# A change to a kernel

A Trainium2 kernel in raw Bass. Each change is traced through the code before it is run; then its result is given, and at the end why.

## The inputs

From the reference program:

~~~python
kernel_name = 'mk_adaln_attn_ffn_d1_seqx_r8_ba4d8b'
~~~

The reference program's inputs, by name, type and shape:

~~~text
x: float32 [8, 128, 512]
itok_B_0_23: int32 [8]
itok_B_4_50: int32 [8]
L0_cond_W: float32 [512, 512]
L0_cond_b: float32 [512]
L0_cond_lora_As: float32 [32, 512, 16]
L0_cond_lora_Bs: float32 [32, 16, 512]
L0_attn_scales_q: float32 [4, 4096]
L0_attn_scales_k: float32 [4, 1024]
L0_attn_scales_v: float32 [4, 1024]
L0_attn_scales_o: float32 [32, 512]
L0_attn_qw_q: int32 [512, 4096]
L0_attn_qw_k: int32 [512, 1024]
L0_attn_qw_v: int32 [512, 1024]
L0_attn_qw_o: int32 [4096, 512]
L0_cond2_A: float32 [64, 512, 16]
L0_cond2_B: float32 [64, 16, 512]
L0_ffn_gamma: float32 [512]
L0_ffn_beta: float32 [512]
L0_ffn_w1: float32 [512, 512]
L0_ffn_b1: float32 [512]
L0_ffn_w3: float32 [512, 512]
L0_ffn_b3: float32 [512]
~~~

## The kernel

This version passes the check below. Parts that the changes do not touch are left out, as marked.

~~~python
import concourse.bass as bass
from concourse import mybir
from contextlib import ExitStack
import numpy as np
F32 = mybir.dt.float32
F32R = mybir.dt.float32r
BF16 = mybir.dt.bfloat16
I32 = mybir.dt.int32
ALU = mybir.AluOpType
ACT = mybir.ActivationFunctionType
AX = mybir.AxisListType
P = 128
B = 8
D = 512
T = B * P
C = D // P
NH, NKV = 32, 8
REP = NH // NKV
R = 16
HALF = T // 2
HB = B // 2
ZERO = 8.0
SCALE = float(1.0 / np.sqrt(np.float32(P)))
MASKED = -3.0e38
MAGIC = 12582912.0
QMAX = 127.0
EPS = 1e-5
TINY = 1e-8
K_ID, K_COS, K_SIN, K_TRI, K_ONE, K_BLK = 0, P, 2 * P, 3 * P, 4 * P, 5 * P
K_MAG, K_END = K_BLK + B, K_BLK + B + 1
def shape_constants():
    t = np.zeros((P, K_END), np.float32)
    t[:, K_ID:K_ID + P] = np.eye(P, dtype=np.float32)
    inv = (np.float32(1.0) / np.power(np.float32(10000.0), np.arange(0, P, 2, dtype=np.float32) / np.float32(P)))
    ang = (np.arange(P, dtype=np.float32)[None, :] * inv.astype(np.float32)[:, None]).astype(np.float32)
    t[:, K_COS:K_COS + P] = np.concatenate([np.cos(ang), np.cos(ang)], 0)
    t[:, K_SIN:K_SIN + P] = np.concatenate([-np.sin(ang), np.sin(ang)], 0)
    t[:, K_TRI:K_TRI + P] = np.where(np.arange(P)[:, None] >= np.arange(P)[None, :], 0.0, MASKED)
    t[:, K_ONE:K_ONE + P] = 1.0
    t[:, K_BLK:K_BLK + B] = np.arange(P)[:, None] // R == np.arange(B)[None, :]
    t[:, K_MAG] = MAGIC
    return t
def build(nc, x, ids_a, ids_b, W, bias, lora_a, lora_b, sc_q, sc_k, sc_v, sc_o, qw_q, qw_k, qw_v, qw_o,
          low_a, low_b, gamma, beta, w1, b1, w3, b3, out):
    const_dram = nc.inline_tensor(shape_constants(), name="shape_constants").ap()
    ctx = ExitStack()
    with ctx:
        ctx.enter_context(nc.allow_non_contiguous_dma(reason="a bias of 512 values, one per partition"))
        def sb(name, shape, dt=F32):
            return ctx.enter_context(nc.sbuf_tensor(name, shape, dt))
        def sem(name):
            return ctx.enter_context(nc.semaphore(name))
        consts = sb("consts", [P, K_END])
        ident, ones = consts[:, K_ID:K_ID + P], consts[:, K_ONE:K_ONE + P]
        cos, sin = consts[:, K_COS:K_COS + P], consts[:, K_SIN:K_SIN + P]
        low_mask = consts[:, K_BLK:K_BLK + B]
        magic = consts[:, K_MAG:K_MAG + 1]
        ident_b = sb("ident_b", [P, P], BF16)
        tri_b = sb("tri_b", [P, P], BF16)
        lora_mask = sb("lora_mask", [P, B])
        accT = sb("accT", [P, C, T])
        h_hi = sb("h_hi", [P, C, T], F32R)
        h_lo = sb("h_lo", [P, C, T], F32R)
        ctx_hi = sb("ctx_hi", [P, 2, T], F32R)
        ctx_lo = sb("ctx_lo", [P, 2, T], F32R)
        wkv_i = sb("wkv_i", [P, 2, C, P], I32)
        wkv = sb("wkv", [P, 2, C, P], F32R)
        wq_i = sb("wq_i", [P, C, REP * P], I32)
        wq = sb("wq", [P, 2, C, P], F32R)
        wo_i = sb("wo_i", [P, 2, D], I32)
        wo = sb("wo", [P, 2, D], F32R)
        stage = sb("stage", [P, 4, HALF])
        kT = sb("kT", [P, T])
        qT = sb("qT", [P, 2, T])
        v_now = sb("v_now", [P, B, P])
        raw_q = sb("raw_q", [P, 2, HALF])
        raw_k = sb("raw_k", [P, 2, HALF])
        raw_v = sb("raw_v", [P, 2, HALF])
        swap_q = sb("swap_q", [P, 2, HALF])
        swap_k = sb("swap_k", [P, 2, HALF])
        rope_c = sb("rope_c", [P, 2, HALF])
        rope_s = sb("rope_s", [P, 2, HALF])
        probs = sb("probs", [P, 2, 2, HALF])
        probsT = sb("probsT", [P, 2, HALF])
        so_cols = sb("so_cols", [P, NH, C])
        so_now = sb("so_now", [P, 2, C])
        sc_cols = sb("sc_cols", [P, NH + 2 * NKV, C])
        sc_now = sb("sc_now", [P, 4, C])
        negmax = sb("negmax", [P, 2, HB])
        rowsum = sb("rowsum", [P, 2, HB])
        rowinv = sb("rowinv", [P, 2, HB])
        bias_col = sb("bias_col", [P, C])
        ffT = sb("ffT", [P, 2, C, D], BF16)
        ff_scale = sb("ff_scale", [P, 2, C])
        ff_inv = sb("ff_inv", [P, 2, C])
        ff_row = sb("ff_row", [P, 2, D])
        rows = sb("rows", [P, 4, D])
        w_q = sb("w_q", [P, 4, D], BF16)
        y_qT = sb("y_qT", [P, 2, 2, C, P], BF16)
        WT = sb("WT", [P, C, D])
        low_bT = sb("low_bT", [P, C, P])
        low_aT = sb("low_aT", [P, D])
        v_flat = v_now[:, :, :].rearrange("p b n -> p (b n)")
        eight = [stage[:, b, :] for b in range(4)] + [raw_v[:, 0, :], raw_v[:, 1, :], v_flat[:, 0:D], v_flat[:, D:2 * D]]
        x_nat = eight
        W_nat = [raw_q[:, 0, :], raw_q[:, 1, :], raw_k[:, 0, :], raw_k[:, 1, :]]
        lA = qT[:, 0, 0:C * P].rearrange("p (c n) -> p c n", c=C)
        lB = qT[:, 0, C * P:C * P + D]
        nA = qT[:, 1, 0:C * P].rearrange("p (c n) -> p c n", c=C)
        nB = qT[:, 1, C * P:C * P + D]
        uT = kT[:, :]
        w_nat = [probs[:, i, j, :] for i in range(2) for j in range(2)] + [swap_q[:, 0, :], swap_q[:, 1, :], swap_k[:, 0, :], swap_k[:, 1, :]]
        w_rounded = [w_q[:, k, :] for k in range(4)] + [y_qT[:, m, k, :, :].rearrange("p c n -> p (c n)") for m in range(2) for k in range(2)]
        diag = probsT[:, :, :]
        sc_nat = rope_c[:, 0, :]
        so_nat = rope_c[0:NH, 1, :]
        low_h = kT[:, :]
        q_flat = qT[:, :, :].rearrange("p a (b i) -> p (a b) i", i=D)
        y_ln = eight
        resid = [q_flat[:, b, :] for b in range(4)] + [WT[:, b, :] for b in range(4)]
        y_tmp, y_h, y_g, y_out = (raw_q, raw_k), rope_c, rope_s, probsT
        y_q = w_q[:, :, :].rearrange("p (m s) n -> p m s n", m=2)
        ids = sb("ids", [1, 2, B], I32)
        stats = sb("stats", [P, B, 6])
        moments = sb("moments", [P, B, 2])
        var = sb("var", [P, B])
        std = sb("std", [P, B])
        rstd = sb("rstd", [P, 3, B])
        y_max = sb("y_max", [P, 2, B])
        y_scale = sb("y_scale", [P, 2, B])
        y_inv = sb("y_inv", [P, 2, B])
        pair = [ctx.enter_context(nc.psum_tensor(f"pair{n}", [P, 2, HALF], F32)) for n in range(3)]
        flow = [ctx.enter_context(nc.psum_tensor(f"flow{n}", [P, HALF], F32)) for n in range(2)]
# ... lines 134 to 142 left out
        d_out = [sem("d_out0"), sem("d_out1")]
        consts_made, dve_own = sem("consts_made"), sem("dve_own")
        xT_done, xT_act, xT_dve = sem("xT_done"), sem("xT_act"), sem("xT_dve")
        WT_done, WT_act, WT_dve = sem("WT_done"), sem("WT_act"), sem("WT_dve")
# ... lines 147 to 151 left out
        lowT_done, lowT_kept = sem("lowT_done"), sem("lowT_kept")
        early_proj, early_first, early_added = sem("early_proj"), sem("early_first"), sem("early_added")
        early_swap_q, early_swap_k = sem("early_swap_q"), sem("early_swap_k")
        early_cos, early_sin, early_scales = sem("early_cos"), sem("early_sin"), sem("early_scales")
        step_done, act_drained, dve_drained = sem("step_done"), sem("act_drained"), sem("dve_drained")
        swapped_q, swapped_k = sem("swapped_q"), sem("swapped_k")
        q_cos, q_sin, q_roped = sem("q_cos"), sem("q_sin"), sem("q_roped")
        k_cos, k_sin, k_roped = sem("k_cos"), sem("k_sin"), sem("k_roped")
        wk_made, wv_made, wq_made, wo_made = sem("wk_made"), sem("wv_made"), sem("wq_made"), sem("wo_made")
        q_scale_set, k_scale_set, v_scale_set = sem("q_scale_set"), sem("k_scale_set"), sem("v_scale_set")
        vT_done, v_kept = sem("vT_done"), sem("v_kept")
        scores_done, negmax_done = sem("scores_done"), sem("negmax_done")
        exp_done, inv_done, probs_done = sem("exp_done"), sem("inv_done"), sem("probs_done")
        probsT_done, probsT_kept = sem("probsT_done"), sem("probsT_kept")
        pv_done, ctx_kept, ctx_split = sem("pv_done"), sem("ctx_kept"), sem("ctx_split")
        so_set, mask_made, table_set = sem("so_set"), sem("mask_made"), sem("table_set")
        lowh_done, lowh_kept, low_done = sem("lowh_done"), sem("lowh_kept"), sem("low_done")
        var_done, std_done, ln_done = sem("var_done"), sem("std_done"), sem("ln_done")
        resT_done, res_kept = sem("resT_done"), sem("res_kept")
        top_found = [sem("y1_top_found"), sem("y2_top_found")]
        rounded = [sem("y1_rounded"), sem("y2_rounded")]
        clipped = [sem("y1_clipped"), sem("y2_clipped")]
        yq_made = [sem("y1q_made"), sem("y2q_made")]
        yT_done = [sem("y1T_done"), sem("y2T_done")]
        yT_kept = [sem("y1T_kept"), sem("y2T_kept")]
        ff_done = [sem("ff1_done"), sem("ff2_done")]
        ff_scaled = [sem("ff1_scaled"), sem("ff2_scaled")]
        b1_added, gelu_done = sem("b1_added"), sem("gelu_done")
        res_half, out_made = sem("res_half"), sem("out_made")
        Q, K, V, O = "q", "k", "v", "o"
        PERIOD = [[(Q, 0), (O, 1), (Q, 1), (Q, 2), (Q, 3), (K, 0), (O, 2), (O, 3), (K, 1), (O, 0)],
# ... lines 183 to 185 left out
        STEPS = [(h, s) for h in range(REP) for s in PERIOD[h]]
        SKIPPED = 3
        def present(h, s, first, last):
            if first and h == 0 and s[0] == O and s[1] > 0:
                return False
            return not (last and (s[0] in (K, V) or s[0] == Q and h >= 2))
        def by_act(s):
            return s[0] != O and s[1] == 0
        def pair_of(h, s, last=False):
            if last and h >= 2:
                return 1 - s[1] % 2 if s[1] else 1
            at = STEPS.index((h, s))
            return at % 3 if at < len(STEPS) - 1 else 1
        ACT_GROUP = sum(by_act(s) for _, s in STEPS)
        DVE_GROUP = len(STEPS) - ACT_GROUP
        def steps_by(g, h, s, first, last):
            if h < 0:
                return len(STEPS) * g - SKIPPED - len(PERIOD[h]) + PERIOD[h].index(s) + 1
            done = [t for t in STEPS if present(*t, first, last)].index((h, s)) + 1
            return done if first else len(STEPS) * g + (done - SKIPPED)
        def drains_by(g, h, s, first, last):
            act = by_act(s)
            if h < 0:
                later = [t for t in PERIOD[h][PERIOD[h].index(s) + 1:] if by_act(t) == act]
                return ACT_GROUP * g - len(later) if act else DVE_GROUP * g - (SKIPPED + len(later))
            mine = [t for t in STEPS if present(*t, first, last) and by_act(t[1]) == act]
            done = mine.index((h, s)) + 1
            if first:
                return done
            return ACT_GROUP * g + done if act else DVE_GROUP * g + (done - SKIPPED)
        def before_on_pair(h, s, first, last):
            here = [t for t in STEPS if present(*t, first, last)]
            earlier = [t for t in here[:here.index((h, s))] if pair_of(*t, last) == pair_of(h, s, last)]
            if earlier:
                return earlier[-1]
            if first:
                return None
            return [(t[0] - REP, t[1]) for t in STEPS if pair_of(*t) == pair_of(h, s, last)][-1]
        STEPS_LOOP = steps_by(NKV - 1, REP - 1, (O, 0), False, True)
        DRAINS_LOOP = drains_by(NKV - 1, REP - 1, (O, 0), False, True)
        Q_PAIRS = [pair[0], pair[1], pair[2], pair[0]]
        V_PAIRS = [pair[1], pair[2], pair[0], pair[1]]
        TAIL_PAIR = {1: 0, 2: 2, 3: 1}
        def score_bank(f, last_head):
            return pair[2][:, f, :] if last_head else flow[f][:, :]
        def over_groups(eng, body):
            body(0, True, False)
            with eng.Fori(1, NKV - 1) as g:
                body(g, False, False)
            body(NKV - 1, False, True)
        def wait(eng, s, n):
            if not isinstance(n, int) or n > 0:
                eng.wait_ge(s, n)
        half = [slice(0, HALF), slice(HALF, T)]
        def linear_bank(k):
            return banks[k]
        def raw(kind):
            return {K: raw_k, V: raw_v}.get(kind, raw_q)
        def early_home(kind, f):
            return raw_v[:, 1, :] if kind == Q and f else raw(kind)[:, f, :]
        def flat(ap):
            return ap.rearrange("p f n -> p (f n)")
        def scale_slot(kind, n=0):
            return {K: 2, V: 3}.get(kind, n % 2)
        def seq(b):
            return slice(b * P, (b + 1) * P)
        def per_seq(ap):
            return ap.rearrange("p (b n) -> p b n", b=HB)
        def on_each_seq(table):
            return table.unsqueeze(1).broadcast_to([P, HB, P])
        block = ctx.enter_context(nc.Block())
        @block.sync
        def _(sp):
# ... lines 259 to 267 left out
            def load_kv(g):
                wait(sp, wk_made, g)
                wait(sp, wv_made, g)
                for j, (w, landed) in enumerate(((qw_k, d_wk), (qw_v, d_wv))):
                    sp.dma_start(wkv_i[:, j, :, :], w[:, bass.ds(g * P, P)].rearrange("(c p) n -> p c n", p=P)).then_inc(landed, 16)
            def load_q(g):
                wait(sp, wq_made, REP * g)
                sp.dma_start(wq_i[:, :, :], qw_q[:, bass.ds(g * REP * P, REP * P)].rearrange("(c p) n -> p c n", p=P)).then_inc(d_wq, 16)
            def load_output(g, h):
                m = REP * g + h
                wait(sp, wo_made, m - 1)
                sp.dma_start(wo_i[:, h % 2, :], qw_o[bass.ds(m * P, P), :]).then_inc(d_wo[h % 2], 16)
            load_kv(0)
# ... lines 281 to 289 left out
            def swap_half(kind, u, f, *before):
                into, done = (swap_k, early_swap_k) if kind == K else (swap_q, early_swap_q)
                for w in before:
                    sp.wait_ge(*w)
                sp.wait_ge(early_added, 3 * u + 3)
                for a, b in ((0, P // 2), (P // 2, 0)):
                    sp.dma_start(into[a:a + P // 2, f, :], early_home(kind, f)[b:b + P // 2, :]).then_inc(done, 16)
            def swap(into, source, done):
                for a, b in ((0, P // 2), (P // 2, 0)):
                    sp.dma_start(into[a:a + P // 2, :, :], source[b:b + P // 2, :, :]).then_inc(done, 16)
# ... lines 300 to 308 left out
            swap(swap_q, raw_q, swapped_q)
            def body(g, first, last, loads=True):
                for h in range(REP):
                    n = REP * g + h
# ... lines 313 to 316 left out
                    if present(h, (Q, 3), first, last):
                        sp.wait_ge(dve_drained, drains_by(g, h, (Q, 3), first, last))
                        wait(sp, q_sin, 2 * n + 2)
                        swap(swap_q, raw_q, swapped_q)
                    if h == 1 and not last:
# ... lines 322 to 337 left out
        def _(pool):
            for c in range(C):
                pool.dma_start(W_nat[c], W[seq(c), :]).then_inc(d_w[c], 16)
            pool.dma_start(sc_nat[:, 0:P], sc_q.rearrange("g (h n) -> (g h) n", n=P)).then_inc(d_sc, 16)
            for j, s in enumerate((sc_k, sc_v)):
# ... lines 343 to 346 left out
            def copy_scale(slot, column, made):
                pool.tensor_copy(sc_now[:, slot:slot + 1, :], sc_cols[:, bass.ds(column, 1), :]).then_inc(made, 1)
# ... lines 349 to 353 left out
            def early_part(table, source, into, f, done):
                pool.tensor_tensor(per_seq(into[:, f, :]), per_seq(source), on_each_seq(table), ALU.mult).then_inc(done, 1)
            def early_add(count, f, target, parts, done):
                pool.wait_ge(early_cos, count)
                pool.wait_ge(early_sin, count)
                pool.tensor_tensor(target[:, half[f]], parts[0][:, f, :], parts[1][:, f, :], ALU.add).then_inc(done, 1)
            for f in range(2):
                pool.wait_ge(early_added, 6 * f + 3)
# ... lines 362 to 374 left out
            def body(g, first, last):
                for h in range(REP):
                    n = REP * g + h
                    ahead = not (last and h == 3)
                    def q_part(table, source, into, ready, done, f):
                        pool.wait_ge(*ready)
                        wait(pool, q_roped, 2 * n + f + 1)
                        pool.tensor_tensor(per_seq(into[:, f, :]), per_seq(source[:, f, :]), on_each_seq(table), ALU.mult).then_inc(done, 1)
                    def q_cosine(f):
                        ready = (early_added, 15) if first and h == 0 else (dve_drained, drains_by(g, h - 1, (Q, 3), first, last))
                        q_part(cos, raw_q, rope_c, ready, q_cos, f)
                    def q_sine(f):
                        q_part(sin, swap_q, rope_s, (swapped_q, 32 * n + 32), q_sin, f)
                    def q_add(f):
                        pool.wait_ge(q_cos, 2 * n + f + 1)
                        pool.wait_ge(q_sin, 2 * n + f + 1)
                        pool.tensor_tensor(qT[:, (h + 1) % 2, half[f]], rope_c[:, f, :], rope_s[:, f, :], ALU.add).then_inc(q_roped, 1)
                    def k_cosine(f):
                        pool.wait_ge(swapped_k, 32 * g + 32)
                        pool.tensor_tensor(per_seq(raw_k[:, f, :]), per_seq(raw_k[:, f, :]), on_each_seq(cos), ALU.mult).then_inc(k_cos, 1)
                    def k_sine(f):
                        pool.wait_ge(swapped_k, 32 * g + 32)
                        pool.tensor_tensor(per_seq(swap_k[:, f, :]), per_seq(swap_k[:, f, :]), on_each_seq(sin), ALU.mult).then_inc(k_sin, 1)
                    def k_add(f):
                        pool.wait_ge(k_cos, 2 * g + f + 1)
                        pool.wait_ge(k_sin, 2 * g + f + 1)
                        pool.wait_ge(scores_done, 2 * n + f + 1)
                        pool.tensor_tensor(kT[:, half[f]], raw_k[:, f, :], swap_k[:, f, :], ALU.add).then_inc(k_roped, 1)
                    def normalise(f):
                        pool.wait_ge(inv_done, 2 * n + f + 1)
                        pr = per_seq(probs[:, 0, f, :])
                        pool.tensor_tensor(pr, pr, rowinv[:, f, :].unsqueeze(2).broadcast_to([P, HB, P]), ALU.mult).then_inc(probs_done, 1)
                    if h == 0 and not last:
                        copy_scale(2, NH + 1 + g, k_scale_set)
# ... lines 409 to 439 left out
            for i in range(B + 5):
                if 2 <= i < B + 2:
                    b = i - 2
                    pool.wait_ge(ff_scaled[0], b + 1)
                    pool.tensor_tensor(y_h[:, b % 2, :], y_h[:, b % 2, :], rows[:, 2, :], ALU.add).then_inc(b1_added, 1)
                if i < B:
                    pool.wait_ge(res_kept, i + 1)
                    pool.tensor_tensor(resid[i], resid[i], rows[:, 3, :], ALU.add).then_inc(res_half, 1)
                if i >= 5:
                    b = i - 5
                    pool.wait_ge(res_half, b + 1)
                    pool.wait_ge(ff_scaled[1], b + 1)
                    if b >= 2:
                        pool.wait_ge(d_out[b % 2], 16 * (b // 2))
                    pool.tensor_tensor(y_out[:, b % 2, :], probs[:, 0, b % 2, :], resid[b], ALU.add).then_inc(out_made, 1)
        @block.scalar
        def _(act):
            act.dma_start(consts[:, 0:P], const_dram[:, 0:P]).then_inc(d_const, 16)
            def load_x(f):
                for b in range(HB * f, HB * f + HB):
                    act.dma_start(x_nat[b], x[b, :, :]).then_inc(d_x[b], 16)
            load_x(0)
            act.dma_start(consts[:, P:K_END], const_dram[:, P:K_END]).then_inc(d_tables, 16)
            load_x(1)
            def load_ff(k):
                act.dma_start(w_nat[k], (w1, w3)[k // C][seq(k % C), :]).then_inc(d_ff[k], 16)
            for k in range(C):
                load_ff(k)
            act.wait_ge(d_const, 16)
            act.activation(std[:, 0:1], ident[:, 0:1], ACT.Exp).then_inc(table_set, 1)
            def keep_x(b, bank):
                act.wait_ge(xT_done, b + 1)
                act.activation(accT[:, :, seq(b)], bank.rearrange("p (c n) -> p c n", c=C), ACT.Copy).then_inc(xT_act, 1)
            for c in range(0, C, 2):
                keep_x(c, banks[c])
                act.wait_ge(WT_done, c + 1)
                act.activation(WT[:, :, seq(c)], banks[4 + c].rearrange("p (c n) -> p c n", c=C), ACT.Copy).then_inc(WT_act, 1)
            def keep_weights(k):
                m, oc = k // C, k % C
                act.wait_ge(ffT_done, k // 2 + 1)
                act.activation(ffT[:, m, :, oc * P:(oc + 2) * P].rearrange("p c (k n) -> p c k n", k=2),
                               banks[7 - k // 2 % 2].bitcast(BF16).rearrange("p (k c n) -> p c k n", k=2, c=C),
                               ACT.Copy).then_inc(ffT_kept, 1)
            def keep_upper(k):
                f, c = k // C, k % C
                act.wait_ge(lin_done, k + 1)
                act.activation(h_hi[:, c, half[f]], linear_bank(k), ACT.Identity, bias=bias_col[:, c:c + 1]).then_inc(hi_made, 1)
# ... lines 487 to 497 left out
            def dequant(dst, src, made):
                act.activation(dst, src, ACT.Copy, bias=-ZERO).then_inc(made, 1)
            def dequant_kv(g, j):
                landed, made = ((d_wk, wk_made), (d_wv, wv_made))[j]
                act.wait_ge(landed, 16 * g + 16)
                dequant(wkv[:, j, :, :], wkv_i[:, j, :, :], made)
            def dequant_q(g, slot):
                act.wait_ge(d_wq, 16 * g + 16)
                dequant(wq[:, slot % 2, :, :], wq_i[:, :, slot * P:(slot + 1) * P], wq_made)
            def early(kind, u, f, n=0):
                act.wait_ge(early_proj, 4 * u + 1)
                act.activation(early_home(kind, f), banks[0], ACT.Copy,
                               scale=sc_now[:, scale_slot(kind, n), 0:1]).then_inc(early_first, 1)
            def early_wide(kind, u, into, n=0):
                act.wait_ge(early_proj, 4 * u + 1)
                act.activation(flat(raw(kind)[:, :, :]), flat(into[:, :, :]), ACT.Copy,
                               scale=sc_now[:, scale_slot(kind, n), 0:1]).then_inc(early_first, 1)
            def exps(n, f, bank):
                act.wait_ge(negmax_done, 2 * n + f + 1)
                for b in range(HB):
                    e = act.activation(probs[:, 0, f, seq(b)], bank[:, seq(b)], ACT.Exp,
                                       bias=negmax[:, f, b:b + 1], accum_out=rowsum[:, f, b:b + 1])
                e.then_inc(exp_done, 1)
            dequant_kv(0, 0)
            dequant_q(0, 0)
            act.wait_ge(early_scales, 3)
            early(K, 0, 0)
            keep_upper(C)
            early(Q, 1, 0)
            keep_upper(C + 1)
            dequant_kv(0, 1)
            dequant_q(0, 1)
            keep_upper(C + 2)
            keep_upper(C + 3)
            for m in range(2):
                act.wait_ge(ffrow_done, m + 1)
# ... lines 534 to 548 left out
            for f in range(2):
                act.wait_ge(vT_done, f + 1)
                act.activation(v_now[:, HB * f:HB * f + HB, :], per_seq(banks[4 + f]), ACT.Copy).then_inc(v_kept, 1)
            def body(g, first, last):
                for h in range(REP):
                    n = REP * g + h
                    def drain_first(kind, n):
                        act.wait_ge(step_done, steps_by(g, h, (kind, 0), first, last))
                        act.activation(flat(raw(kind)[:, :, :]), flat(pair[pair_of(h, (kind, 0), last)][:, :, :]), ACT.Copy,
                                       scale=sc_now[:, scale_slot(kind, h), 0:1]).then_inc(act_drained, 1)
                    def keep_turned(f):
                        act.wait_ge(probsT_done, 2 * n + f + 1)
                        act.activation(probsT[:, f, :], flow[f][:, :], ACT.Copy).then_inc(probsT_kept, 1)
                    def keep_values(turned, f):
                        act.wait_ge(vT_done, 2 * turned + f + 1)
                        act.activation(v_now[:, HB * f:HB * f + HB, :], per_seq(flow[f][:, :]), ACT.Copy).then_inc(v_kept, 1)
                    def keep_upper_context(f):
                        act.wait_ge(pv_done, 2 * n + f + 1)
                        act.activation(ctx_hi[:, h % 2, half[f]], flow[f][:, :], ACT.Copy).then_inc(ctx_kept, 1)
                    act.wait_ge(d_wo[h % 2], 16 * (2 * g + h // 2 + 1))
                    if not (first and h < 2):
                        act.wait_ge(step_done, steps_by(g, h - 1, (O, 3), first, last))
                    dequant(wo[:, h % 2, :], wo_i[:, h % 2, :], wo_made)
                    if present(h, (Q, 0), first, last) and not (first and h == 0):
                        dequant_q(g + (h + 2) // REP, (h + 2) % REP)
                    if h == 0 and not first:
                        keep_values(g, 1)
                    exps(n, 0, score_bank(0, last and h == 3))
                    if present(h, (Q, 0), first, last):
                        act.wait_ge(q_scale_set, n + 1)
                        act.wait_ge(q_cos, 2 * n + 2)
                        act.wait_ge(swapped_q, 32 * n + 32)
                        drain_first(Q, n + 2)
                    exps(n, 1, score_bank(1, last and h == 3))
                    if h < 2 and not last:
                        dequant_kv(g + 1, h)
                    keep_turned(0)
                    if last:
                        keep_turned(1)
                        keep_upper_context(0)
                    else:
                        keep_upper_context(0)
                        keep_turned(1)
                    if h == 0 and not last:
                        act.wait_ge(k_scale_set, g + 1)
                        act.wait_ge(k_roped, 2 * g + 2)
                        drain_first(K, g + 1)
                    if h == 2 and not last:
                        act.wait_ge(v_scale_set, g + 1)
# ... lines 598 to 607 left out
            def keep_yT(m, b):
                act.wait_ge(yT_done[m], b + 1)
                act.activation(y_qT[:, m, b % 2, :, :],
                               banks[4 * m + b % 2][:, 0:C * P // 2].bitcast(BF16).rearrange("p (c n) -> p c n", c=C),
                               ACT.Copy).then_inc(yT_kept[m], 1)
            def round_rows(m, b, src):
                act.wait_ge(top_found[m], b + 1)
                if b >= 2:
                    act.wait_ge(yq_made[m], b - 1)
                act.activation(y_tmp[m][:, b % 2, :], src, ACT.Identity, bias=magic,
                               scale=y_inv[:, m, b:b + 1]).then_inc(rounded[m], 1)
            def take_magic(m, b):
                act.wait_ge(clipped[m], b + 1)
                if b >= 2:
                    act.wait_ge(yT_done[m], b - 1)
                act.activation(y_q[:, m, b % 2, :], y_tmp[m][:, b % 2, :], ACT.Copy, bias=-MAGIC).then_inc(yq_made[m], 1)
# ... lines 624 to 644 left out
        def _(dve):
            own = [0]
            def link(ins):
                own[0] += 1
                ins.then_inc(dve_own, 1)
                dve.wait_ge(dve_own, own[0])
            dve.wait_ge(d_const, 16)
            dve.tensor_copy(ident_b[:, :], ident).then_inc(consts_made, 1)
            def quantise_weights(k):
                m, c = k // C, k % C
                src, scale, inv = w_nat[k], ff_scale[:, m, c:c + 1], ff_inv[:, m, c:c + 1]
                dve.wait_ge(d_ff[k], 16)
                link(dve.tensor_reduce(inv, src, AX.X, ALU.max, apply_absolute_value=True))
                link(dve.tensor_scalar(scale, inv, 1.0 / QMAX, TINY, ALU.mult, ALU.max))
                link(dve.reciprocal(inv, scale))
                link(dve.tensor_scalar(src, src, inv, MAGIC, ALU.mult, ALU.add))
                link(dve.tensor_scalar(src, src, MAGIC + QMAX, MAGIC - QMAX, ALU.min, ALU.max))
                dve.tensor_scalar(w_rounded[k], src, MAGIC, None, ALU.subtract).then_inc(ffq_made, 1)
                dve.tensor_scalar(diag[:, m, seq(c)], ident, scale, None, ALU.mult).then_inc(diag_made, 1)
            def keep_x(b, bank):
                dve.wait_ge(xT_done, b + 1)
                dve.tensor_copy(accT[:, :, seq(b)], bank.rearrange("p (c n) -> p c n", c=C)).then_inc(xT_dve, 1)
            for c in range(1, C, 2):
                keep_x(c, banks[c])
                dve.wait_ge(WT_done, c + 1)
                dve.tensor_copy(WT[:, :, seq(c)], banks[4 + c].rearrange("p (c n) -> p c n", c=C)).then_inc(WT_dve, 1)
            def keep_scales():
                dve.wait_ge(scT_done, 1)
                dve.tensor_scalar(sc_cols[:, 0:NH, :], banks[6][:, 0:P].rearrange("p (g h) -> p h g", g=C), SCALE, None, ALU.mult).then_inc(scT_kept, 1)
                for j in range(2):
                    a = P + C * NKV * j
                    dve.tensor_copy(sc_cols[:, NH + NKV * j:NH + NKV * (j + 1), :],
                                    banks[6][:, a:a + C * NKV].rearrange("p (g h) -> p h g", g=C)).then_inc(scT_kept, 1)
                a = P + 2 * C * NKV
                dve.tensor_copy(so_cols[:, :, :], banks[6][:, a:a + C * NH].rearrange("p (c h) -> p h c", c=C)).then_inc(scT_kept, 1)
            def keep_lora_rows(f):
                dve.wait_ge(u_done, f + 1)
                dve.tensor_tensor(per_seq(uT[:, half[f]]), per_seq(banks[4 + f]),
                                  lora_mask[:, HB * f:HB * f + HB].unsqueeze(2).broadcast_to([P, HB, P]),
                                  ALU.mult).then_inc(u_kept, 1)
            def keep_rest(k):
                f, c = k // C, k % C
                dve.wait_ge(hi_made, k + 1)
                dve.scalar_tensor_tensor(out=h_lo[:, c, half[f]], in0=linear_bank(k), scalar=bias_col[:, c:c + 1],
                                         in1=h_hi[:, c, half[f]], op0=ALU.add, op1=ALU.subtract).then_inc(lo_made, 1)
            dve.wait_ge(d_tables, 16)
            dve.tensor_scalar(lora_mask[:, :], low_mask, 2.0, None, ALU.mult).then_inc(mask_made, 1)
            dve.tensor_copy(tri_b[:, :], consts[:, K_TRI:K_TRI + P]).then_inc(consts_made, 1)
            dve.wait_ge(mask_made, 1)
            quantise_weights(0)
            quantise_weights(1)
            keep_x(5, banks[5])
            keep_x(7, banks[7])
            quantise_weights(2)
            quantise_weights(3)
            quantise_weights(4)
            keep_scales()
            quantise_weights(5)
            keep_lora_rows(0)
            quantise_weights(6)
            keep_lora_rows(1)
            quantise_weights(7)
            for k in range(C):
                keep_rest(k)
            def early_groups(kind, u, f, n=0):
                into = early_home(kind, f)
                dve.wait_ge(early_first, u + 1)
                for j in range(1, C):
                    dve.wait_ge(early_proj, 4 * u + j + 1)
                    if j > 1:
                        dve.wait_ge(early_added, 3 * u + j - 1)
                    dve.scalar_tensor_tensor(out=into, in0=banks[j], scalar=sc_now[:, scale_slot(kind, n), j:j + 1], in1=into,
                                             op0=ALU.mult, op1=ALU.add).then_inc(early_added, 1)
            def early_wide(kind, u, pairs, n=0):
                into = flat(raw(kind)[:, :, :])
                dve.wait_ge(early_first, u + 1)
                for j in range(1, C):
                    dve.wait_ge(early_proj, 4 * u + j + 1)
                    if j > 1:
                        dve.wait_ge(early_added, 3 * u + j - 1)
                    dve.scalar_tensor_tensor(out=into, in0=flat(pairs[j][:, :, :]), scalar=sc_now[:, scale_slot(kind, n), j:j + 1],
                                             in1=into, op0=ALU.mult, op1=ALU.add).then_inc(early_added, 1)
            def maxima(n, f, last_head=False):
                dve.wait_ge(scores_done, 2 * n + f + 1)
                dve.tensor_reduce(negmax[:, f, :], per_seq(score_bank(f, last_head)), AX.X, ALU.max, negate=True).then_inc(negmax_done, 1)
            dve.wait_ge(early_scales, 3)
            early_groups(K, 0, 0)
            keep_rest(C)
            early_groups(Q, 1, 0)
            keep_rest(C + 1)
            keep_rest(C + 2)
            keep_rest(C + 3)
            early_groups(K, 2, 1)
            early_groups(Q, 3, 1)
            maxima(0, 0)
            early_wide(Q, 4, Q_PAIRS, n=1)
            early_wide(V, 5, V_PAIRS)
            maxima(0, 1)
            def body(g, first, last):
                for h in range(REP):
                    n = REP * g + h
                    def inverse(f):
                        dve.wait_ge(exp_done, 2 * n + f + 1)
                        dve.reciprocal(rowinv[:, f, :], rowsum[:, f, :]).then_inc(inv_done, 1)
                    def drain(kind, j):
# ... lines 750 to 758 left out
                        dve.scalar_tensor_tensor(out=into, in0=flat(pair[pair_of(h, (kind, j), last)][:, :, :]),
                                                 scalar=sc_now[:, scale_slot(kind, h), j:j + 1], in1=into,
                                                 op0=ALU.mult, op1=ALU.add).then_inc(dve_drained, 1)
                    def add_output(c):
                        if not present(h, (O, c), first, last):
# ... lines 764 to 770 left out
                        dve.scalar_tensor_tensor(out=a, in0=flat(pair[pair_of(h, (O, c), last)][:, :, :]),
                                                 scalar=so_now[:, (h if c == 0 else h - 1) % 2, c:c + 1],
                                                 in1=a, op0=ALU.mult, op1=ALU.add).then_inc(dve_drained, 1)
                    def split_context(f):
                        dve.wait_ge(ctx_kept, 2 * n + f + 1)
                        dve.tensor_tensor(ctx_lo[:, h % 2, half[f]], flow[f][:, :], ctx_hi[:, h % 2, half[f]],
                                          ALU.subtract).then_inc(ctx_split, 1)
# ... lines 778 to 810 left out
            for i, c in enumerate(range(1, C)):
                dve.wait_ge(step_done, STEPS_LOOP + i + 1)
                dve.wait_ge(dve_drained, drains_by(NKV - 1, REP - 1, (O, c), False, True))
                a = accT[:, c, :]
                dve.scalar_tensor_tensor(out=a, in0=flat(pair[TAIL_PAIR[c]][:, :, :]), scalar=so_now[:, (NH - 1) % 2, c:c + 1],
                                         in1=a, op0=ALU.mult, op1=ALU.add).then_inc(dve_drained, 1)
            for f in range(2):
                dve.wait_ge(lowh_done, f + 1)
# ... lines 819 to 842 left out
            def find_top(m, b, src):
                top = y_max[:, m, b:b + 1]
                link(dve.tensor_reduce(top, src, AX.X, ALU.max, apply_absolute_value=True))
                link(dve.tensor_scalar(y_scale[:, m, b:b + 1], top, 1.0 / QMAX, TINY, ALU.mult, ALU.max))
                dve.reciprocal(y_inv[:, m, b:b + 1], y_scale[:, m, b:b + 1]).then_inc(top_found[m], 1)
            def clip(m, b):
                dve.wait_ge(rounded[m], b + 1)
                t = y_tmp[m][:, b % 2, :]
                dve.tensor_scalar(t, t, MAGIC + QMAX, MAGIC - QMAX, ALU.min, ALU.max).then_inc(clipped[m], 1)
            def scale_product(m, b, out):
                dve.wait_ge(ff_done[m], b + 1)
                dve.scalar_tensor_tensor(out=out, in0=banks[4 * m + 2 + b % 2], scalar=y_scale[:, m, b:b + 1],
                                         in1=ff_row[:, m, :], op0=ALU.mult, op1=ALU.mult).then_inc(ff_scaled[m], 1)
# ... lines 856 to 879 left out
        def _(pe):
            pe.wait_ge(d_const, 16)
            def turn_x(b, bank):
                pe.wait_ge(d_x[b], 16)
                for c in range(C):
                    mm = pe.transpose(bank[:, seq(c)], x_nat[b][:, seq(c)], ident)
                mm.then_inc(xT_done, 1)
            def lora_rows(f):
                for c in range(C):
                    mm = pe.matmul(banks[4 + f], lA[:, c, :], accT[:, c, half[f]], start=(c == 0), stop=(c == C - 1))
                mm.then_inc(u_done, 1)
            for o in range(C):
                turn_x(o, banks[o])
                pe.wait_ge(d_w[o], 16)
                for c in range(C):
                    mm = pe.transpose(banks[4 + o][:, seq(c)], W_nat[o][:, seq(c)], ident)
                mm.then_inc(WT_done, 1)
            def turn_scales():
                pe.wait_ge(xT_act, 4)
                pe.wait_ge(d_sc, 64)
                pe.transpose(banks[6][:, 0:P], sc_nat[:, 0:P], ident)
                for j in range(2):
                    a = P + C * NKV * j
                    pe.transpose(banks[6][:, a:a + C * NKV], sc_nat[0:C * NKV, (1 + j) * P:(2 + j) * P],
                                 ident[0:C * NKV, 0:C * NKV])
                for c in range(C):
                    a = P + 2 * C * NKV + NH * c
                    mm = pe.transpose(banks[6][:, a:a + NH], so_nat[:, seq(c)], ident[0:NH, 0:NH])
                mm.then_inc(scT_done, 1)
            def turn_weights(k):
                pe.wait_ge(ffq_made, k + 2)
                if k >= 4:
                    pe.wait_ge(ffT_kept, k // 2 - 1)
                bank = banks[7 - k // 2 % 2].bitcast(BF16)
                for i in range(2):
                    for c in range(C):
                        mm = pe.transpose(bank[:, (i * C + c) * P:(i * C + c + 1) * P], w_rounded[k + i][:, seq(c)], ident_b[:, :])
                mm.then_inc(ffT_done, 1)
            def linear(k):
                f, o = k // C, k % C
                for c in range(C):
                    pe.matmul(linear_bank(k), WT[:, c, seq(o)], accT[:, c, half[f]], start=(c == 0), stop=False)
            def linear_lora(k):
                f, o = k // C, k % C
                pe.wait_ge(u_kept, f + 1)
                pe.matmul(linear_bank(k), lB[:, seq(o)], uT[:, half[f]], start=False, stop=True).then_inc(lin_done, 1)
            pe.wait_ge(xT_act, 2)
            pe.wait_ge(xT_dve, 2)
            pe.wait_ge(WT_act, 2)
            pe.wait_ge(WT_dve, 2)
            linear(0)
            for b in range(HB, B):
                turn_x(b, banks[b])
            for k in range(1, C):
                linear(k)
            turn_scales()
            pe.wait_ge(xT_dve, 4)
            pe.wait_ge(consts_made, 2)
            turn_weights(0)
            pe.wait_ge(d_la, 16 * 2 * B)
            lora_rows(0)
            pe.wait_ge(scT_kept, 4)
            turn_weights(2)
            lora_rows(1)
            turn_weights(4)
            for k in range(C):
                linear_lora(k)
            turn_weights(6)
            def early_project(kind, u, f, n=0):
                for j in range(C):
                    if j == 0:
                        wait(pe, early_first, u)
                    else:
                        wait(pe, early_added, 3 * (u - 1) + j)
                    w = {K: wkv[:, 0, j, :], V: wkv[:, 1, j, :]}.get(kind)
                    if w is None:
                        w = wq[:, n, j, :]
                    pe.matmul(banks[j], w, h_hi[:, j, half[f]], start=True, stop=False)
                    pe.matmul(banks[j], w, h_lo[:, j, half[f]], start=False, stop=True).then_inc(early_proj, 1)
            def scores(f, par, bank):
                pe.matmul(bank, ident_b[:, :], on_each_seq(tri_b[:, :]), start=True, stop=False)
                for b in range(HB):
                    t = seq(HB * f + b)
                    mm = pe.matmul(bank[:, seq(b)], qT[:, par, t], kT[:, t], start=False, stop=(b == HB - 1))
                mm.then_inc(scores_done, 1)
            def turn_values(f, bank):
                for b in range(HB):
                    mm = pe.transpose(bank[:, seq(b)], raw_v[:, f, seq(b)], ident)
                mm.then_inc(vT_done, 1)
            def double_step(into, w, upper, lower):
                for f in range(2):
                    pe.matmul(into[:, f, :], w, upper[:, half[f]], start=True, stop=False)
                    mm = pe.matmul(into[:, f, :], w, lower[:, half[f]], start=False, stop=True)
                mm.then_inc(step_done, 1)
            def early_wide(kind, j, into):
                w = wkv[:, 1, j, :] if kind == V else wq[:, 1, j, :]
                for f in range(2):
                    pe.matmul(into[:, f, :], w, h_hi[:, j, half[f]], start=True, stop=False)
                    mm = pe.matmul(into[:, f, :], w, h_lo[:, j, half[f]], start=False, stop=True)
                mm.then_inc(early_proj, 1)
            linear(4)
# ... lines 981 to 995 left out
            for m in range(2):
                pe.matmul(banks[4 + m], ones, diag[:, m, :], start=True, stop=True).then_inc(ffrow_done, 1)
            pe.wait_ge(lo_made, 2 * C)
            early_project(K, 2, 1)
            early_project(Q, 3, 1)
            pe.wait_ge(k_roped, 1)
            pe.wait_ge(q_roped, 1)
            scores(0, 0, score_bank(0, False))
            pe.wait_ge(d_na, 16 * 2 * B)
            for c in range(C):
                mm = pe.transpose(banks[7][:, seq(c)], nB[:, seq(c)], ident)
            mm.then_inc(lowT_done, 1)
            pe.wait_ge(ffrow_kept, 2)
            for c in range(C):
                mm = pe.transpose(banks[4][:, seq(c)], nA[:, c, :], ident)
            mm.then_inc(lowT_done, 1)
            pe.wait_ge(wq_made, 2)
# ... lines 1013 to 1036 left out
                    def free_pair(kind, j):
                        before = before_on_pair(h, (kind, j), first, last)
                        if before is not None:
                            drained = act_drained if by_act(before[1]) else dve_drained
                            pe.wait_ge(drained, drains_by(g, *before, first, last))
                        elif pair_of(h, (kind, j), last) == 2:
                            pe.wait_ge(v_kept, 2)
                        else:
                            pe.wait_ge(early_added, 17 if pair_of(h, (kind, j), last) == 0 else 18)
                    def project(kind, j):
                        if not present(h, (kind, j), first, last):
                            return
                        if j == 0:
                            ready, count = {Q: (wq_made, n + 3), K: (wk_made, g + 2), V: (wv_made, g + 2)}[kind]
                            pe.wait_ge(ready, count)
                        w = {Q: wq[:, h % 2, j, :], K: wkv[:, 0, j, :], V: wkv[:, 1, j, :]}[kind]
                        free_pair(kind, j)
                        double_step(pair[pair_of(h, (kind, j), last)], w, h_hi[:, j, :], h_lo[:, j, :])
                    def output(c):
                        if not present(h, (O, c), first, last):
                            return
                        slot = (h if c == 0 else h - 1) % 2
                        if c == 0:
                            pe.wait_ge(wo_made, n + 1)
                            pe.wait_ge(ctx_split, 2 * n + 2)
                        free_pair(O, c)
                        double_step(pair[pair_of(h, (O, c), last)], wo[:, slot, seq(c)], ctx_hi[:, slot, :], ctx_lo[:, slot, :])
                    def turn_probs(f):
                        pe.wait_ge(probs_done, 2 * n + f + 1)
                        if last and h == 3:
                            pe.wait_ge(ctx_split, 2 * (n - 1) + f + 1)
                        for b in range(HB):
                            mm = pe.transpose(flow[f][:, seq(b)], probs[:, 0, f, seq(b)], ident)
                        mm.then_inc(probsT_done, 1)
                    def context(f):
                        if h == 0:
                            pe.wait_ge(v_kept, 2 * g + f + 1)
                        pe.wait_ge(probsT_kept, 2 * n + f + 1)
                        for b in range(HB):
                            mm = pe.matmul(flow[f][:, seq(b)], v_now[:, HB * f + b, :], probsT[:, f, seq(b)],
                                           start=(b == 0), stop=(b == HB - 1), skip_group_check=True)
                        mm.then_inc(pv_done, 1)
                    def values_ahead(f):
                        if h == 3 and not last:
                            if f == 0:
                                pe.wait_ge(dve_drained, drains_by(g, h, (V, 3), first, last))
                            pe.wait_ge(ctx_split, 2 * n + f + 1)
                            turn_values(f, flow[f])
# ... lines 1085 to 1142 left out
            for c in range(1, C):
                here = [t for t in STEPS if present(*t, False, True) and pair_of(*t, True) == TAIL_PAIR[c]]
                pe.wait_ge(dve_drained, drains_by(NKV - 1, *[t for t in here if not by_act(t[1])][-1], False, True))
                slot = (NH - 1) % 2
                double_step(pair[TAIL_PAIR[c]], wo[:, slot, seq(c)], ctx_hi[:, slot, :], ctx_lo[:, slot, :])
# ... lines 1148 to 1154 left out
            for b in range(B):
                pe.matmul(banks[b], low_h[:, seq(b)], low_aT[:, :], start=True, stop=True).then_inc(low_done, 1)
            for b in range(B):
                pe.wait_ge(ln_done, b + 1)
# ... lines 1159 to 1161 left out
            def turn_rows(m, b):
                pe.wait_ge(yq_made[m], b + 1)
                if b >= 2:
                    pe.wait_ge(yT_kept[m], b - 1)
                else:
                    pe.wait_ge(res_kept, B)
                for c in range(C):
                    mm = pe.transpose(banks[4 * m + b % 2][:, c * P // 2:(c + 1) * P // 2].bitcast(BF16), y_q[:, m, b % 2, seq(c)], ident_b[:, :])
                mm.then_inc(yT_done[m], 1)
            def layer(m, b):
                pe.wait_ge(yT_kept[m], b + 1)
                if b >= 2:
                    pe.wait_ge(ff_scaled[m], b - 1)
                for c in range(C):
                    mm = pe.matmul(banks[4 * m + 2 + b % 2], y_qT[:, m, b % 2, c, :], ffT[:, m, c, :],
                                   start=(c == 0), stop=(c == C - 1))
                mm.then_inc(ff_done[m], 1)
# ... lines 1179 to 1187 left out
_INS = ['x', 'itok_B_0_23', 'itok_B_4_50', 'L0_cond_W', 'L0_cond_b', 'L0_cond_lora_As', 'L0_cond_lora_Bs',
# ... lines 1189 to 1191 left out
def kernel(**inputs):
# ... lines 1193 to 1196 left out
    for name in _INS:
        a = np.ascontiguousarray(inputs[name])
        arrays[f"in_{name}"] = a
        args.append(nc.dram_tensor(f"in_{name}", a.shape, mybir.dt.from_np(a.dtype), kind="ExternalInput").ap())
    out = nc.dram_tensor("out", (B, P, D), F32, kind="ExternalOutput").ap()
# ... lines 1202 to 1205 left out
~~~

## The check

Each version is built for the chip and then run in the instruction-level simulator with its race detector on. The run must end, and the outputs must be finite and agree with the reference within bounds. A version can fail by a data race, a semaphore race, a deadlock, NaN or inf, wrong values, a read of memory that it has not written, or a refusal by the build. The simulator fills memory that was never written with NaN and refuses most reads of bytes that still belong to an earlier tile.

## Change 1, to the kernel above

~~~diff
--- before.py
+++ after.py
@@ -86,6 +86,7 @@
         so_now = sb("so_now", [P, 2, C])
         sc_cols = sb("sc_cols", [P, NH + 2 * NKV, C])
         sc_now = sb("sc_now", [P, 4, C])
+        junk = sb("junk", [P, 1])
         negmax = sb("negmax", [P, 2, HB])
         rowsum = sb("rowsum", [P, 2, HB])
         rowinv = sb("rowinv", [P, 2, HB])
@@ -164,6 +165,7 @@
         exp_done, inv_done, probs_done = sem("exp_done"), sem("inv_done"), sem("probs_done")
         probsT_done, probsT_kept = sem("probsT_done"), sem("probsT_kept")
         pv_done, ctx_kept, ctx_split = sem("pv_done"), sem("ctx_kept"), sem("ctx_split")
+        junk_done = sem("junk_done")
         so_set, mask_made, table_set = sem("so_set"), sem("mask_made"), sem("table_set")
         lowh_done, lowh_kept, low_done = sem("lowh_done"), sem("lowh_kept"), sem("low_done")
         var_done, std_done, ln_done = sem("var_done"), sem("std_done"), sem("ln_done")
@@ -726,7 +728,10 @@
                                              in1=into, op0=ALU.mult, op1=ALU.add).then_inc(early_added, 1)
             def maxima(n, f, last_head=False):
                 dve.wait_ge(scores_done, 2 * n + f + 1)
-                dve.tensor_reduce(negmax[:, f, :], per_seq(score_bank(f, last_head)), AX.X, ALU.max, negate=True).then_inc(negmax_done, 1)
+                dve.tensor_copy(junk[:, :], low_mask[:, 0:1]).then_inc(junk_done, 1)
+                for b in range(HB):
+                    ins = dve.tensor_tensor_reduce(out=probs[:, 1, f, seq(b)], in0=score_bank(f, last_head)[:, seq(b)], in1=consts[:, K_TRI:K_TRI + P], scale=-1.0, scalar=-MASKED, op0=ALU.add, op1=ALU.min, accum_out=negmax[:, f, b:b + 1])
+                ins.then_inc(negmax_done, 1)
             dve.wait_ge(early_scales, 3)
             early_groups(K, 0, 0)
             keep_rest(C)
~~~

### Trace

1. The diff, hunk by hunk.
 - Hunk 1: new SBUF buffer `junk`, `[P, 1]` F32, 4 bytes per partition.
 - Hunk 2: new semaphore `junk_done`.
 - Hunk 3, in `maxima`: the single `tensor_reduce` becomes a `tensor_copy` from `low_mask[:, 0:1]` to `junk`, then four `tensor_tensor_reduce`. Each reads 128 columns of the score bank and `consts[:, K_TRI:K_TRI + P]`, writes `probs[:, 1, f, seq(b)]`, and puts one column into `negmax[:, f, b:b + 1]`. Only the fourth increments `negmax_done`.

2. `junk`: does any reader meet unwritten bytes? Nothing printed reads it; it is only written. Its source `low_mask` lies in `consts` columns 640 to 647, loaded under `d_tables`, and the Vector stream has `dve.wait_ge(d_tables, 16)` before building `lora_mask` from it. Four bytes of growth is negligible. Rewrites on successive calls come from the same engine, with further waits between calls. No fault.

3. `junk_done`: one increment per `maxima` call and no printed wait on it. No wait can be met wrongly and none can starve.

4. Count of `negmax_done`: does one increment per call remain? The loop keeps the last instruction in `ins` and increments once, so call (n, f) reaches 2n + f + 1 as before. For n = 0, f = 0 the value is 1, matching `act.wait_ge(negmax_done, 2 * n + f + 1)`; for n = 31, f = 1 it is 64. The Trainium skill's PSUM page states that the VectorE queue is strict FIFO; the three earlier columns precede the marked instruction in that queue.

5. Operands: in0 is PSUM (`flow[f]`, or `pair[2]` for the last head), in1 is SBUF. The PSUM page allows at most one PSUM tensor input on VectorE, which holds here. Both are F32, the output is F32 in SBUF, and all start at partition 0, so the quadrant hang does not arise. The bank reads stay between `scores_done` and `negmax_done`, the same interval as before.

6. Does `probs[:, 1, f, :]` hold live data? `w_nat[2]` and `w_nat[3]` alias `probs[:, 1, 0, :]` and `probs[:, 1, 1, :]`. Their reader is `quantise_weights(2)` and `(3)`, on the Vector queue, with many waits before `maxima(0, 0)`. The landing DMAs were awaited through `d_ff[k]`. Printed softmax and final-layer code uses only `probs[:, 0, ...]`. Between calls on one half, the route negmax_done, exps, `exp_done`, `inverse` orders the rewrites. No printed collision.

7. In1 bytes: `K_TRI` columns 384 to 511 are under `d_tables`, already waited on by Vector for `tri_b`. Written before read.

8. Arithmetic: is the causal mask already in the bank? `scores` starts with `pe.matmul(bank, ident_b[:, :], on_each_seq(tri_b[:, :]), start=True, stop=False)`, which places bf16(-3.0e38) wherever column exceeds row, then adds q·k. So for row 0, column 1 of sequence 0 the bank holds about -3.0e38, finite because the largest fp32 magnitude is about 3.403e38.
The new instruction adds the table again through `op0=ALU.add`. That element becomes about -3.0e38 + -3.0e38 = -6.0e38, beyond fp32, hence -inf. VectorE computes in fp32, so no wider intermediate rescues it. With `scale=-1.0` applied to the sum, the value written to `probs[:, 1, 0, 1]` is +inf.

9. Does the infinity reach `negmax`? With op1 min and start `-MASKED` = 3.0e38, row 0 takes min(3.0e38, -s00, inf, ...) = -s00. Row 64 has 65 unmasked terms, row 127 has no masked one; each minimum is minus the true maximum. So the exponent bias would be right, and the final output finite. The infinity stays in the scratch output, which no printed line reads.

10. Is the infinity nevertheless present on every schedule? Each 128 by 128 block has 8128 masked elements, and each is stored as an infinity by the first call `maxima(0, 0)`. Were scale instead applied to in0 before the add, the masked terms would nearly cancel to a rounding difference between bf16 and fp32, around 1e35 to 1e36, and could spoil the minimum when negative; the written form reads as scaling the sum.

11. Weighing: ordering, counts, operand placement and aliases close. The doubled mask overflows for certain at the first score block, in a stored intermediate; the maxima survive it. The forecast is a non-finite value on the way; the doubt is whether an infinity in unread scratch is reported.

Verdict before the run: it produces NaN or inf (chance of passing: 24 in 100).

### Result

The version failed with a data race.

~~~text
RaceCondition: Single-core race (core 0)
WRITE(junk) without proper synchronization with prior op WRITE(junk) which is DVE instruction #123, but this WRITE is only synchronized with DVE instructions through #122.
Prior Instruction I-2062 : DVE TensorCopy wait:S[scores_done]>=3 out=[dt.float32@junk_set:[[1, 128], [1, 1]]] in=[dt.float32@consts_set+640:[[649, 128], [1, 1]]]  update:S[junk_done]++1
Current Instruction I-2074 : DVE TensorCopy wait:S[scores_done]>=4 out=[dt.float32@junk_set:[[1, 128], [1, 1]]] in=[dt.float32@consts_set+640:[[649, 128], [1, 1]]]  update:S[junk_done]++1
~~~

## Trying a fix

The message names two Vector copies into `junk`. The prior one is DVE instruction #123, I-2062, behind `scores_done` >= 3, which is `maxima(1, 0)`. The current one, I-2074, stands behind `scores_done` >= 4, `maxima(1, 1)`, and is synchronized only through #122, one short. The line at fault is `dve.tensor_copy(junk[:, :], low_mask[:, 0:1])`: every call rewrites the same bytes, and nothing waits for its `junk_done` increment. Step 2 relied on the shared engine and on waits between calls, but queue order alone is no completion, and no wait between these two covers #123. The four reductions switch half and column with `f`, so the message does not concern them. One repair is to make each copy wait for the previous one. Call (n, f) follows 2n + f earlier copies, so a wait for that count of `junk_done` inside `maxima` covers all callers at once, without removing the copy.

~~~diff
--- before.py
+++ after.py
@@ -729,4 +729,5 @@
             def maxima(n, f, last_head=False):
                 dve.wait_ge(scores_done, 2 * n + f + 1)
+                wait(dve, junk_done, 2 * n + f)
                 dve.tensor_copy(junk[:, :], low_mask[:, 0:1]).then_inc(junk_done, 1)
                 for b in range(HB):
~~~

The first call skips the wait, and each later one waits for an increment issued earlier in its own queue, so no cycle arises. Later increments are ordered after the wait. Reductions on one half are separated by `exp_done` and `inverse`. Two risks stay: left-out lines may use `probs[:, 1, ...]`, and the infinities of step 8 may be reported, though the run got past the first score blocks without that. Both weigh less than the closed race. Chance of passing: 77 in 100.

The patched version passed the check.

The run confirms that waiting for 2n + f counts of `junk_done` removes the report and ends within bounds; the patched version was not run on a chip. The order is real, so the patch cures the race. It gives up nothing of the change: the copy and the four reductions stay. The same run gave no report of the unread infinities that step 8 predicts; it does not show that they were stored. That `exp_done` and `inverse` separate reductions on one half rests partly on left-out lines of `body`.

## Why change 1 failed

The rule comes from the message: two Vector writes to the same bytes need a wait or an explicit drain that covers the first. Before the change `maxima` wrote only `negmax`, which has a slot per `f`, reused only in the next head; there the `exp_done` wait in `inverse` likely stands in between, and it covers the last marked instruction, since `exps` first needed `negmax_done`.

On a chip the race is harmless by the code: both copies write the same constant and no printed line reads `junk`. The Trainium skill's VectorE page warns of same-engine read-after-write, and nothing reads here.

The trace in hindsight. Step 2 went wrong: "Rewrites on successive calls come from the same engine, with further waits between calls." No such wait was named for f = 0 and f = 1 of one head. Step 3 noted that nothing waits on `junk_done` but asked only about counts. The printed helper `link`, which makes Vector wait on `dve_own` between its own dependent instructions, showed that queue order is not enough. Step 6 names a route for `probs`, which has a half per `f`; that route does not serve `junk`, which both halves share. Step 4 stands: the patched version also marks only the fourth instruction. Step 11 was wrong to count ordering as closed, and the verdict named NaN or inf where the run stopped at a data race.

The patched version keeps the doubled mask of step 8 and passes. That agrees with step 9, by which the maxima survive. If `scale` applies to the sum, as steps 8 and 10 read it, infinities land in unread scratch and the check did not report them; the run shows no stored value of that scratch.

To carry over. When a Vector instruction rewrites bytes that an earlier Vector instruction wrote, such as a scratch buffer reused on every call, name a wait or an explicit drain that covers the previous write; shared queue order, or a wait on another engine's count that does not itself follow that write, does not satisfy this checker, even if nothing reads the buffer.
